# Softmax tile granularity in attention: half-width probability tiles in five slots, with both exponentials taken straight from PSUM

A Trainium2 kernel in raw Bass, reviewed for correctness before it was run.

## The reference

~~~python
import numpy as np
import jax
import jax.numpy as jnp
def _softmax(x, axis=-1):
    return jax.nn.softmax(x, axis=axis)
def _gelu(x):
    return jax.nn.gelu(x, approximate=True)
def _silu(x):
    return jax.nn.silu(x)
def _sigmoid(x):
    return jax.nn.sigmoid(x)
def _layernorm(x, axis=-1, eps=1e-05):
    m = jnp.mean(x, axis=axis, keepdims=True)
    v = jnp.var(x, axis=axis, keepdims=True)
    return (x - m) / jnp.sqrt(v + eps)
def _scatter_add(tgt, idx, src, axis=0):
    return tgt.at[idx].add(src)
def _segment_sum(src, seg, n):
    return jax.ops.segment_sum(src, seg, n)
kernel_name = 'mk_seq_preln_d1_jaxref_r4_43890f'
def setup_inputs(seed: int=0):
    np.random.seed(seed)
    _w = jnp.asarray
    def _L0_attn_setup():
        import jax, jax.numpy as jnp
        import numpy as np
        HEADS = 32
        key = jax.random.key(seed)
        ks = jax.random.split(key, 5)
        H = 1024
        B, S = (2, 512)
        w_scale = 1.0 / np.sqrt(H)
        return {'x': jax.random.normal(ks[0], (B, S, H), dtype=jnp.float32), 'attn_qkvw': jax.random.normal(ks[1], (H, 3 * H), dtype=jnp.float32) * w_scale, 'attn_qkvb': jax.random.normal(ks[2], (3 * H,), dtype=jnp.float32) * 0.02, 'attn_ow': jax.random.normal(ks[3], (H, H), dtype=jnp.float32) * w_scale, 'attn_ob': jax.random.normal(ks[4], (H,), dtype=jnp.float32) * 0.02}
    _L0_attn_in = _L0_attn_setup()
    def _L0_ffn_setup():
        import jax, jax.numpy as jnp
        import numpy as np
        D = 1024
        F = 2752
        B, S = (4, 512)
        key = jax.random.key(seed)
        k_x, k_g, k_u, k_d = jax.random.split(key, 4)
        scale = 0.02
        return {'x': jax.random.normal(k_x, (B, S, D), dtype=jnp.float32), 'W_gate': jax.random.normal(k_g, (F, D), dtype=jnp.float32) * scale, 'W_up': jax.random.normal(k_u, (F, D), dtype=jnp.float32) * scale, 'W_down': jax.random.normal(k_d, (D, F), dtype=jnp.float32) * scale}
    _L0_ffn_in = _L0_ffn_setup()
    _d = {'L0_attn_x': _L0_attn_in['x'], 'L0_attn_attn_qkvw': _L0_attn_in['attn_qkvw'], 'L0_attn_attn_qkvb': _L0_attn_in['attn_qkvb'], 'L0_attn_attn_ow': _L0_attn_in['attn_ow'], 'L0_attn_attn_ob': _L0_attn_in['attn_ob'], 'L0_ffn_W_gate': _L0_ffn_in['W_gate'], 'L0_ffn_W_up': _L0_ffn_in['W_up'], 'L0_ffn_W_down': _L0_ffn_in['W_down']}
    _x0 = _d['L0_attn_x']
    _d['L0_attn_x'] = jax.random.normal(jax.random.fold_in(jax.random.key(seed), 1), (2, 1024, 1024), dtype=_x0.dtype)
    del _x0
    return _d
def reference(L0_attn_x, L0_attn_attn_qkvw, L0_attn_attn_qkvb, L0_attn_attn_ow, L0_attn_attn_ob, L0_ffn_W_gate, L0_ffn_W_up, L0_ffn_W_down):
    def _L0_attn_ref(x, attn_qkvw, attn_qkvb, attn_ow, attn_ob):
        import jax, jax.numpy as jnp
        import numpy as np
        HEADS = 32
        B, S, H = x.shape
        hd = H // HEADS
        scale = 1.0 / np.sqrt(hd)
        qkv = x @ attn_qkvw + attn_qkvb
        qkv = qkv.reshape(B, S, 3, HEADS, hd)
        q = jnp.transpose(qkv[:, :, 0], (0, 2, 1, 3))
        k = jnp.transpose(qkv[:, :, 1], (0, 2, 1, 3))
        v = jnp.transpose(qkv[:, :, 2], (0, 2, 1, 3))
        scores = jnp.einsum('bhqd,bhkd->bhqk', q, k) * scale
        probs = jax.nn.softmax(scores, axis=-1)
        ctx = jnp.einsum('bhqk,bhkd->bhqd', probs, v)
        ctx = jnp.transpose(ctx, (0, 2, 1, 3)).reshape(B, S, H)
        return ctx @ attn_ow + attn_ob
    def _L0_ffn_ref(x, W_gate, W_up, W_down):
        import jax, jax.numpy as jnp
        import numpy as np
        D = 1024
        F = 2752
        B, S = (4, 512)
        out_shape = x.shape[:-1] + (W_down.shape[0],)
        xt = x.reshape(-1, x.shape[-1])
        up = xt @ W_up.T
        gate = jax.nn.silu(xt @ W_gate.T)
        y = gate * up @ W_down.T
        return y.reshape(out_shape)
    x = L0_attn_x
    x = x + _L0_attn_ref(_layernorm(x, axis=-1), L0_attn_attn_qkvw, L0_attn_attn_qkvb, L0_attn_attn_ow, L0_attn_attn_ob)
    x = x + _L0_ffn_ref(_layernorm(x, axis=-1), L0_ffn_W_gate, L0_ffn_W_up, L0_ffn_W_down)
    return x
_drawn_inputs = setup_inputs
def setup_inputs(seed=0):
    import zlib
    import numpy as np
    out = dict(_drawn_inputs(seed))
    spreads = {}
    factors = {'L0_attn_attn_qkvb': 2.756, 'L0_attn_attn_ob': 2.815}
    for name, (base, spread) in spreads.items():
        noise = np.random.default_rng([zlib.crc32(name.encode()), seed]).standard_normal(out[name].shape)
        drawn = base * np.exp(spread * noise) if base else spread * noise
        out[name] = jnp.asarray(drawn.astype(out[name].dtype))
    for name, factor in factors.items():
        out[name] = (out[name] * factor).astype(out[name].dtype)
    return out
~~~

## The kernel before

This version passed the check below.

Parts that the change does not touch are left out, as marked.

~~~python
import concourse.bass as bass
from concourse import mybir
from contextlib import ExitStack
B, S, H, HEADS, HD, F = 2, 1024, 1024, 32, 32, 2752
P = 128
KT = H // P
TT = S // P
NF = (F + P - 1) // P
FL = F - (NF - 1) * P
GH = 8
NG = HEADS // GH
ALL = B * HEADS
VW = 66
NPU = 3
LAG = 1
PAIRS = ALL * TT
MOVED = 20
LEAD = 48
PACE = 3
AHEAD = 11
EPS = 1e-5
SCALE = HD ** -0.5
POOL_PL = (1, 4, 6)
NU = NF - 1
CH = NF // 2
DP = TT // 2 * B
AHEAD_G = 5
RING = 7
NW = 3 * NG
FIRST = [(0,), (1,), (2, 3), (4, 5), (6, 7)]
PARTS = [[(0, 0)], [(1, 1), (0, 1), (0, 0)], [(1, 1), (0, 1)], [(0, 1), (0, 0)], [(1, 1), (0, 1), (0, 0), (1, 0)], [(1, 0)], [(1, 1)]]
TAKEN = [0, 2, 4, 6, 8, 10, 11, 11, 11]
TAKEN_4 = [0, 2, 4, 6, 7, 9, 11, 11, 11]
PLACE = [(0, 1, 2, 3, 4, 5, 6), (1, 2, 4)]
WHOLE = (0, 3, 5, 6)
def schedule():
# ... lines 37 to 42 left out
    follow = {}
    def due():
        clock[0] += 1
        for d in later:
            d[0] -= 1
        for d in [d for d in later if d[0] <= 0]:
            later.remove(d)
            step(*d[1])
            for units, s in follow.get(d[1][0], lambda *a: ())(*d[1][1:]):
                defer(units, *s)
    def until(*s):
        while s not in made:
            due()
# ... lines 56 to 325 left out
    rest, pend, sums, parts = [], [], [], []
    def context(j, t, half):
        if t == 0 and half == 0:
            while ("v", j // GH, TT - 1, KT - 1) not in made:
# ... lines 330 to 333 left out
            step("u", j, half)
            if half == 1:
                defer(2, "ust", j)
                if j % 4 == 3:
                    sums.append(j // 4)
    def inverse(c):
        until("ust", 4 * c + 3)
        step("zin", c)
        defer(6 if c < B * KT - 1 else 4, "zinv", c)
    last = 2 * PAIRS
    current = None
    for u in range(last):
        j, t, half = u // 16, u // 2 % TT, u % 2
        if u % 16 == 0:
            load_stack(j + 2)
        if u % 34 == 20 and u < 34 * TT:
            step("sload", u // 34)
            for h in range(2):
                defer(8 + 8 * h, "sstat", u // 34, h)
        if u == 34 * TT + 8:
# ... lines 354 to 360 left out
                defer(16 + 16 * n, "xbo", n)
        if sums and u % 4 == 2:
            c = sums.pop(0)
            inverse(c)
            parts += [(u + 9, c, 0), (u + 40, c, 1)]
        if parts and u >= parts[0][0]:
            _, c, h = parts.pop(0)
            until("rst", c)
            defer(1, "cin", c, h)
        if half == 0:
            if t == 0:
                until("mst", j)
            step("p", j, t)
            rest.append((j, t))
            if len(rest) > 1:
                pend.append(rest.pop(0))
                step("pl", *pend[-1])
            current = pend.pop(0) if len(pend) > LAG else None
        n = u + 2 * AHEAD
        if n < last:
            scores(n // 16, n // 2 % TT, n % 2)
        due()
        if current:
            context(*current, half)
        fill((u + 1) / 2)
    while rest:
        pend.append(rest.pop(0))
        step("pl", *pend[-1])
    while pend:
        j, t = pend.pop(0)
        for half in range(2):
            context(j, t, half)
            due()
    c = sums.pop(0)
    inverse(c)
    for h in range(2):
        defer(7 + h, "cin", c, h)
    run(bg)
    run(project(1))
    while later:
        due()
    feed_forward(step)
# ... lines 403 to 521 left out
def of_qk(c, what, half):
    return (c * 2 + what) * 2 + half + 1
def of_tile(j, t, half):
    return (j * TT + t) * 2 + half + 1
def of_split(i):
    return 4 * (i + 1)
def of_weights_of(i):
# ... lines 529 to 563 left out
def of_combined(m):
    q, f = divmod(m, CH)
    return sum(CH * (len(p) - 1) for p in PARTS[:q]) + (f + 1) * (len(PARTS[q]) - 1)
def of_y_part(block, j):
    return {"x": j, "z": DP + 2 * j, "u": DP + 2 * j + 1, "y": 3 * DP + j}[block] + 1
def of_pair_hi(n, i):
    return 4 * (i + 1) if n == 2 else 16 + 6 * (i + 1)
def of_pair(n, i):
    return 4 * (i + 1) if n == 2 else 16 + 8 * (i + 1)
def of_pair_tile(j, t):
    return j * TT + t + 1
def on_pool(n):
    return n % TT in POOL_PL and n // TT < ALL - 1
def pool_lows(n):
    heads = min(n // TT, ALL - 1)
    return heads * len(POOL_PL) + (sum(m < n % TT for m in POOL_PL) if heads < ALL - 1 else 0)
class Line:
    def __init__(self, engine, sems):
        self.engine, self.sems, self.passed = engine, sems, {}
    def wait_ge(self, name, n):
        if n > self.passed.get(name, 0):
            self.passed[name] = n
            self.engine.wait_ge(self.sems[name], n)
SEMS = ["d_const", "d_idt", "d_w", "g_wh", "a_wh", "v_wl", "p_tr", "a_xh", "v_xl", "v_st", "v_var", "a_sd", "v_rq", "v_n", "d_s", "v_ss",
        "p_v", "a_vh", "v_vl", "p_qk", "a_qh", "v_ql", "d_stg0", "d_stg1", "d_st0", "d_st1", "d_st2",
# ... lines 589 to 592 left out
        "p_g", "a_x", "v_po", "a_sl", "v_h", "g_hs", "v_ms", "g_t", "a_th", "v_tl", "a_sh", "v_sl", "a_dx", "v_dp", "g_y", "d_out", "p_y", "v_one", "g_one"] + [f"d_x{t}" for t in range(4)] + [f"d_t{i}" for i in range(CH)] + [f"d_a{q}" for q in range(7)]
SEMS += [f"d_wo{half}{n}" for half in range(2) for n in range(2)]
SEMS += ["d_wk0", "d_wk1", "d_ws0", "d_ws1", "d_bk"] + [f"d_b{q}" for q in range(7)] + [f"d_h{i}" for i in range(3)] + [f"d_yi{i}" for i in range(4)] + [f"d_n{t}" for t in range(TT)]
def program(nc, x, wqkv, bqkv, wo, bo, wgu, wt, wd, ident, out):
    f32, f32r = mybir.dt.float32, mybir.dt.float32r
    ALU, ACT, AX = mybir.AluOpType, mybir.ActivationFunctionType, mybir.AxisListType
    ctx = ExitStack()
    with ctx:
        s = {name: ctx.enter_context(nc.semaphore(name)) for name in SEMS}
        pp = ctx.enter_context(nc.psum_tensor("pp", [P, 2, 512], f32))
        ps = [pp[:, 0, :], pp[:, 1, :]] + [ctx.enter_context(nc.psum_tensor(f"ps{i}", [P, 512], f32)) for i in range(2, 8)]
        def sb(name, shape, dt=f32):
            return ctx.enter_context(nc.sbuf_tensor(name, shape, dt))
        base = -(-nc.sbuf_base // 32) * 32
        xh = sb("xh", [P, KT, S], f32r)
        xl = sb("xl", [P, KT, S], f32r)
        idt = sb("idt", [P, P])
        bqkv_c = sb("bqkv_c", [P, 3 * KT])
        mv = sb("mv", [P, 4, TT, 2])
        st6 = sb("st6", [P, TT, 12])
# ... lines 613 to 617 left out
        zone = nc.sbuf_base + (base - nc.sbuf_base) % 1024
        def at(name, kb, shape, dt=f32, start=None):
            return nc.alloc_sbuf_tensor_at(name, shape, dt, offset=(zone if start is None else start) + int(1024 * kb))
        wh = at("wh", 0, [P, 2, KT, 256], f32r)
        wl = at("wl", 16, [P, 2, KT, 256], f32r)
        wraw = at("wraw", 32, [P, KT, 256])
        stg = [at(f"stg{i}", 40 + 4 * i, [P, 2, 512], f32r) for i in range(2)]
        qst = [at(f"qst{i}", 48 + 8 * i, [P, S], f32r) for i in range(3)]
        kst = [at(f"kst{i}", 52 + 8 * i, [P, S], f32r) for i in range(3)]
        pu = [at(f"pu{i}", 72 + 8 * i, [P, 2, 512]) for i in range(NPU)]
        pl = [at(f"pl{i}", 72 + 8 * i, [P, 2, 512], f32r) for i in range(NPU)]
        phs = [at(f"ph{i}", (76, 84, 149, 32)[i], [P, 2, 512], f32r) for i in range(NPU + 1)]
        def ph_of(j, t):
            i = (of_pair_tile(j, t) - 1) % NPU
            return phs[i + (i == NPU - 1 and j >= MOVED)]
        uu = [at(f"uu{i}", 92 + 4 * i, [65, S]) for i in range(2)]
        mh = at("mh", 100, [TT, 2, P], f32r)
        ml = at("ml", 101, [TT, 2, P], f32r)
        vt = [at(f"vt{i}", (102, 118.5)[i], [P, TT, GH, VW], f32r) for i in range(2)]
        ca, cb, cr = ([at(f"{n}{i}", (135, 72)[i] + k, [P, 512]) for i in range(2)] for n, k in (("ca", 0), ("cb", 2), ("cr", 4)))
        ch, cl = ([at(f"{n}{i}", (135, 72)[i] + k, [P, 512], f32r) for i in range(2)] for n, k in (("ch", 2), ("cl", 4)))
        ln_x = [at(f"ln_x{i}", 80 + 4 * i, [P, H]) for i in range(4)]
        ln_n = [at(f"ln_n{i}", (40, 44, 120, 124)[i], [P, H]) for i in range(4)]
        ln_s = at("ln_s", 141, [P, H])
# ... lines 642 to 676 left out
        def internal(name, shape):
            return nc.dram_tensor(name, shape, f32, kind="Internal").ap()
# ... lines 679 to 689 left out
        plan = schedule()
        def halves(half):
            return slice(512 * half, 512 * half + 512)
        def tile_of(t):
            return slice(P * t, P * t + P)
        def tile_at(m):
# ... lines 696 to 730 left out
        def pe_program(e):
            pe = Line(e, s)
            freed = {}
            def claim(bank, name, n):
# ... lines 735 to 737 left out
                return ps[bank]
            def product3(dst, ah, al, bh, bl, k, last):
                e.matmul(dst, ah, bh, start=(k == 0), stop=False)
                e.matmul(dst, al, bh, start=False, stop=False)
                return e.matmul(dst, ah, bl, start=False, stop=last)
            for step in plan:
                what, *at_ = step
                if what == "tr":
# ... lines 746 to 751 left out
                        src = ln_n[t % 4]
                        if t >= 2:
                            pe.wait_ge("v_xl", of_tr(n, t - 2, g))
                    else:
                        bk_t, src = tr_bank(n, t, g), turn[n][t]
                        if t >= 2:
                            pe.wait_ge("a_e", of_pair_hi(n, t // 2 - 1))
                            pe.wait_ge("v_e", of_pair(n, t // 2 - 1))
                        elif n == 2:
                            pe.wait_ge("a_p", PAIRS)
                            pe.wait_ge("v_mx", of_tile(ALL - 1, TT - 1, 1))
                            pe.wait_ge("v_ml", ALL)
                            if 2 * t in freed:
                                pe.wait_ge(*freed[2 * t])
                                pe.wait_ge(*freed[2 * t + 1])
                        else:
                            pe.wait_ge("a_u", 2 * ALL)
                            pe.wait_ge("v_o", of_o(B * TT - 1, 1))
                    pe.wait_ge("d_idt", 16)
# ... lines 771 to 774 left out
                elif what == "v":
# ... lines 776 to 781 left out
                    if g == 0 and t == 0 and k % 2 == 0:
                        pe.wait_ge("v_wl", k // 2 + 1)
                    z, w = tile_of(t), 3 * g % 2
                    i = product3(bk[:, 0:256], xh[:, k, z], xl[:, k, z], wh[:, w, k, :], wl[:, w, k, :], k, k == KT - 1)
# ... lines 786 to 798 left out
                elif what == "a":
# ... lines 800 to 802 left out
                    bk_a = claim(bank_of[step], "v_mx", of_tile(j, t, half))
                    e.matmul(bk_a[:, :], qst[j % 3][:, tile_of(t)], kst[j % 3][:, halves(half)],
                             start=True, stop=True).then_inc(s["p_a"], 1)
                elif what == "mrow":
                    j, = at_
                    pe.wait_ge("v_mm", j + 1)
                    bk_a = claim(bank_of[step], "v_ml", j + 1)
                    e.transpose(bk_a[0:TT, 0:P], mm[:, j % 2, :], idt[:, :]).then_inc(s["p_m"], 1)
                elif what == "p":
                    j, t = at_
                    if t == 0:
                        pe.wait_ge(f"d_m{j % 2}", 32 * (j // 2 + 1))
                    pe.wait_ge("a_p", of_pair_tile(j, t) - 1)
                    e.matmul(pp[:, 0, :], kst[j % 3][:, tile_of(t)], qst[j % 3][:, halves(0)], start=True, stop=True)
                    e.matmul(pp[:, 1, :], kst[j % 3][:, tile_of(t)], qst[j % 3][:, halves(1)],
                             start=True, stop=True).then_inc(s["p_st"], 1)
                elif what == "ctx":
                    j, t, half = at_
                    n = of_pair_tile(j, t)
                    bk_c = ps[4 + half]
                    vv = vt[j // GH % 2][:, t, j % GH, 0:65]
                    if t == 0:
                        pe.wait_ge("a_u", 2 * (j - 1) + half + 1)
                        pe.wait_ge("v_vl", of_v(j // GH, TT - 1))
                        pe.wait_ge("v_one", 2)
                    pe.wait_ge("a_ph", n)
                    e.matmul(bk_c[0:65, :], vv, ph_of(j, t)[:, half, :], start=(t == 0), stop=False)
                    if on_pool(n - 1):
                        pe.wait_ge("g_pl", pool_lows(n))
                    else:
                        pe.wait_ge("v_pl", n - pool_lows(n))
                    e.matmul(bk_c[0:65, :], vv, pl[(n - 1) % NPU][:, half, :], start=False, stop=(t == TT - 1)).then_inc(s["p_pv"], 1)
                elif what == "o":
                    n, half, k = at_
                    sl, z = n % 3, halves(half)
                    if k == 0:
                        pe.wait_ge(f"d_ct{sl}", 32 * (n // 3 + 1))
                        bk = claim(bank_of["o", n, half], "v_o", of_o(n, half))
                    pe.wait_ge(f"d_wo{half}{k // 4}", 64)
                    i = product3(bk[:, :], ct[sl][:, 0, k, :], ct[sl][:, 1, k, :], xh[:, k, z], xl[:, k, z], k, k == KT - 1)
                    if k == KT - 1:
# ... lines 844 to 890 left out
        def act_program(e):
            act = Line(e, s)
            for what, *at_ in plan:
# ... lines 894 to 902 left out
                elif what == "whi" and at_[0] < 2:
                    i, n = at_
                    act.wait_ge("d_w", 16 * (i + 1))
                    e.activation(wh[:, i, 2 * n:2 * n + 2], wraw[:, 2 * n:2 * n + 2, :], ACT.Copy).then_inc(s["a_wh"], 1)
                elif what == "trh":
                    n, t, g = at_
# ... lines 909 to 914 left out
                    act.wait_ge("p_tr", of_tr(n, t, g))
                    e.activation(xh[:, 4 * g:4 * g + 4, tile_of(t)], bk[:, :].rearrange("p (k c) -> p k c", k=4), ACT.Copy).then_inc(s["a_xh"], 1)
                elif what == "vh":
                    g, t = at_
                    act.wait_ge("p_v", of_v(g, t))
                    if g >= 2:
                        act.wait_ge("p_pv", of_tile(GH * (g - 1) - 1, TT - 1, 1))
                    else:
                        act.wait_ge("p_tr", of_tr(0, TT - 1, 1) if g else 0)
                    src = ps[bank_of["v", g, t]][:, 0:256].rearrange("p (h d) -> p h d", d=HD)
                    e.activation(vt[g % 2][:, t, :, 0:HD], src, ACT.Copy).then_inc(s["a_vh"], 1)
                elif what == "qh":
                    c, kind, half = at_
                    n = of_qk(c, kind, half)
                    sl = (n - 1) % 2
                    act.wait_ge("p_qk", n)
                    act.wait_ge("d_const", 16)
                    act.wait_ge("p_tr", of_tr(c // KT, TT - 1, 1))
                    act.wait_ge(f"d_stg{sl}", 32 * ((n - 1) // 2))
                    bias = bqkv_c[:, KT * kind + c % KT:KT * kind + c % KT + 1]
                    e.activation(stg[sl][:, 0, :], ps[bank_of["qk", c, kind, half]][:, :], ACT.Identity, bias=bias).then_inc(s["a_qh"], 1)
                elif what == "ones":
                    act.wait_ge("v_n", of_norm(0, TT - 1))
                elif what == "p":
                    j, t = at_
                    n = of_pair_tile(j, t)
                    sl = (n - 1) % NPU
                    act.wait_ge("p_st", n)
                    act.wait_ge("p_pv", 2 * (n - NPU))
                    e.activation(pu[sl][:, :, :], pp[:, :, :], ACT.Exp, scale=SCALE).then_inc(s["a_p"], 1)
                    if j >= MOVED:
                        act.wait_ge("v_wl", of_split(NW - 1))
                    act.wait_ge("a_p", n)
                    e.activation(ph_of(j, t)[:, :, :], pu[sl][:, :, :], ACT.Copy).then_inc(s["a_ph"], 1)
                elif what == "u":
                    j, half = at_
                    act.wait_ge("p_pv", of_tile(j, TT - 1, half))
                    act.wait_ge(f"d_u{j % 2}", 48 * (j // 2))
                    e.activation(uu[j % 2][:, halves(half)], ps[4 + half][0:65, :], ACT.Copy).then_inc(s["a_u"], 1)
                elif what == "ch":
                    c, half = at_
                    n = of_part(c, half)
                    i = int(n == 2 * B * KT)
# ... lines 958 to 963 left out
                elif what == "ohi":
                    i, = at_
                    act.wait_ge("d_o", 16 * (i + 1))
                    act.wait_ge("d_os", 32 * i)
                    e.activation(ohi[:, :, :], oraw[:, :, :], ACT.Copy).then_inc(s["a_oh"], 1)
                elif what == "e":
                    n, i = at_
# ... lines 971 to 975 left out
                    for q, m, g in moves:
                        act.wait_ge("p_tr", of_tr(n, 2 * i + m, g))
                        src = tr_bank(n, m, g)[:, :].rearrange("p (k c) -> p k c", k=4)
                        to = eh[WHOLE.index(q)][:, :, :] if n == 3 and q in (5, 6) else part[q]
                        e.activation(to, src, ACT.Copy).then_inc(s["a_e"], 1)
                    if n == 3:
                        for k, q in enumerate((0, 3)):
                            act.wait_ge("v_e", of_pair(n, i) - 7)
                            e.activation(eh[k][:, :, :], part[q], ACT.Copy).then_inc(s["a_e"], 1)
                elif what == "bhi":
                    b, m = at_
# ... lines 987 to 993 left out
                    for i in range(2):
                        z = slice(2 * i, 2 * i + 2)
                        e.activation(bh[q][:, z, :], block_raw(b, m)[:, z, :], ACT.Copy).then_inc(s["a_bh"], 1)
                elif what == "gsp":
                    u, q = at_
# ... lines 999 to 1003 left out
                    if n < RING:
                        act.wait_ge("p_o", of_o(B * TT - (3, 1)[n > 4], 1))
                    e.activation(gh[n % RING][:, :, :], gu_operand(u, q), ACT.Copy).then_inc(s["a_gh"], 1)
                elif what == "g":
                    u, q = at_
# ... lines 1009 to 1042 left out
        def dve_program(e):
# ... lines 1044 to 1060 left out
            for what, *at_ in plan:
# ... lines 1062 to 1102 left out
                elif what == "nnorm":
# ... lines 1104 to 1107 left out
                    e.tensor_scalar(src[:, :], src[:, :], mv[:, n, r, 0:1], rq[:, n, r:r + 1],
                                    ALU.subtract, ALU.mult).then_inc(s["v_n"], 1)
                elif what == "trl":
                    n, t, g = at_
                    bk = ps[bank_of["tr", n, t, g]] if n == 1 else ps[2 * (t % 2) + g]
                    dve.wait_ge("a_xh", of_tr(n, t, g))
                    z, k = tile_of(t), slice(4 * g, 4 * g + 4)
                    e.tensor_tensor(xl[:, k, z], bk[:, :].rearrange("p (k c) -> p k c", k=4), xh[:, k, z], ALU.subtract).then_inc(s["v_xl"], 1)
                elif what == "wlo":
                    i, n = at_
                    sl, z = i % 2, slice(2 * n, 2 * n + 2)
                    dve.wait_ge(*of_wh(i, n))
                    e.tensor_tensor(wl[:, sl, z], wraw[:, z, :], wh[:, sl, z], ALU.subtract).then_inc(s["v_wl"], 1)
                elif what == "vl":
                    g, t = at_
                    dve.wait_ge("a_vh", of_v(g, t))
                    src = ps[bank_of["v", g, t]][:, 0:256].rearrange("p (h d) -> p h d", d=HD)
                    hi, lo = vt[g % 2][:, t, :, 0:HD], vt[g % 2][:, t, :, HD:2 * HD]
                    e.tensor_tensor(lo, src, hi, ALU.subtract).then_inc(s["v_vl"], 1)
                elif what == "ql":
                    c, kind, half = at_
# ... lines 1129 to 1132 left out
                    e.scalar_tensor_tensor(stg[sl][:, 1, :], ps[bank_of["qk", c, kind, half]][:, :], bias, stg[sl][:, 0, :],
                                           ALU.add, ALU.subtract).then_inc(s["v_ql"], 1)
                elif what == "ones":
                    dve.wait_ge("p_tr", of_tr(0, TT - 1, 1))
                    for i in range(2):
                        e.memset(vt[i][:, :, :, 64:65].bitcast(f32), 1.0).then_inc(s["v_one"], 1)
                elif what == "a":
                    j, t, half = at_
                    dve.wait_ge("p_a", of_tile(j, t, half))
                    e.reduce_max(mx[:, j % 2, t, half:half + 1], ps[bank_of["a", j, t, half]][:, :], AX.X).then_inc(s["v_mx"], 1)
                elif what == "mm":
                    j, = at_
                    dve.wait_ge("v_mx", of_tile(j, TT - 1, 1))
                    e.reduce_max(mm[:, j % 2, :], mx[:, j % 2, :, :], AX.X).then_inc(s["v_mm"], 1)
                elif what == "mrow":
                    j, = at_
                    bk = ps[bank_of["mrow", j]]
                    dve.wait_ge("p_m", j + 1)
                    dve.wait_ge(f"d_m{j % 2}", 32 * (j // 2))
                    e.tensor_copy(mh[:, j % 2, :], bk[0:TT, 0:P]).then_inc(s["v_mh"], 1)
                    dve.wait_ge("v_mh", j + 1)
                    e.tensor_tensor(ml[:, j % 2, :], bk[0:TT, 0:P], mh[:, j % 2, :], ALU.subtract).then_inc(s["v_ml"], 1)
                elif what == "pl":
                    j, t = at_
                    n = of_pair_tile(j, t)
                    sl = (n - 1) % NPU
                    if not on_pool(n - 1):
                        dve.wait_ge("a_ph", n)
                        e.tensor_tensor(pl[sl][:, :, :], pu[sl][:, :, :], ph_of(j, t)[:, :, :], ALU.subtract).then_inc(s["v_pl"], 1)
                elif what == "zinv":
                    c, = at_
                    dve.wait_ge(f"d_z{c % 2}", 16 * (c // 2 + 1))
                    e.reciprocal(zt[c % 2][:, :], zt[c % 2][:, :]).then_inc(s["v_r"], 1)
                elif what == "cdiv":
                    c, half = at_
                    if c == B * KT - 1:
                        dve.wait_ge(f"d_c{half}", 96 if half else 96 * of_part(c, half))
                        e.tensor_tensor(ca[half][:, :], ca[half][:, :], cb[half][:, :], ALU.add).then_inc(s["v_cs"], 1)
                        dve.wait_ge("v_cs", 2 * half + 1)
                        e.tensor_tensor(ca[half][:, :], ca[half][:, :], cr[half][:, :], ALU.mult).then_inc(s["v_cs"], 1)
                elif what == "cl":
# ... lines 1174 to 1177 left out
                    bias = bqkv_c[:, 2 * KT + c % KT:2 * KT + c % KT + 1]
                    e.scalar_tensor_tensor(cl[i][:, :], ca[i][:, :], bias, ch[i][:, :], ALU.add, ALU.subtract).then_inc(s["v_cl"], 1)
                elif what == "olo":
                    i, = at_
                    dve.wait_ge("a_oh", i + 1)
                    e.tensor_tensor(olo[:, :, :], oraw[:, :, :], ohi[:, :, :], ALU.subtract).then_inc(s["v_ol"], 1)
                elif what == "osum":
                    n, half = at_
                    z = halves(half)
                    dve.wait_ge("p_o", of_o(n, half))
                    dve.wait_ge("g_xr", n + 1)
                    e.tensor_tensor(xr[n % 3][:, z], ps[bank_of["o", n, half]][:, :], xr[n % 3][:, z], ALU.add).then_inc(s["v_o"], 1)
                elif what == "e":
                    n, i = at_
# ... lines 1192 to 1196 left out
                    dve.wait_ge("a_e", copied + 3)
                    e.tensor_tensor(part[3], b12, part[0], ALU.subtract).then_inc(s["v_e"], 1)
                    dve.wait_ge("a_e", copied + 4)
                    e.tensor_tensor(part[2], b22, part[2], ALU.subtract).then_inc(s["v_e"], 1)
                    dve.wait_ge("v_e", first + 1)
                    e.tensor_tensor(part[1], b22, part[3], ALU.subtract).then_inc(s["v_e"], 1)
                    dve.wait_ge("v_e", first + 3)
                    e.scalar_tensor_tensor(part[4], b21, -1.0, part[1], ALU.mult, ALU.add).then_inc(s["v_e"], 1)
                    if n == 3:
                        e.tensor_tensor(el[2][:, :, :], b21, eh[2][:, :, :], ALU.subtract).then_inc(s["v_e"], 1)
                        e.tensor_tensor(el[3][:, :, :], b22, eh[3][:, :, :], ALU.subtract).then_inc(s["v_e"], 1)
                        for k, q in enumerate((0, 3)):
                            dve.wait_ge("a_e", copied + 5 + k)
                            e.tensor_tensor(el[k][:, :, :], part[q], eh[k][:, :, :], ALU.subtract).then_inc(s["v_e"], 1)
                elif what == "blo":
                    b, m = at_
                    q = PLACE[b][m]
                    for i in range(2):
                        z = slice(2 * i, 2 * i + 2)
                        dve.wait_ge("a_bh", of_block(b, m) - 1 + i)
                        e.tensor_tensor(bl[q][:, z, :], block_raw(b, m)[:, z, :], bh[q][:, z, :], ALU.subtract).then_inc(s["v_bl"], 1)
                elif what == "gsp":
                    u, q = at_
# ... lines 1220 to 1272 left out
                elif what == "hsp":
                    v, = at_
                    dve.wait_ge("a_sh", v + 1)
                    e.tensor_tensor(sl_[v % 3][:, :, :], sraw[v % 3][:, :, :], sh[v % 3][:, :, :], ALU.subtract).then_inc(s["v_sl"], 1)
                elif what == "tsp":
                    m, = at_
                    a = m % (2 * CH)
                    dve.wait_ge("a_th", m + 1)
                    e.tensor_tensor(tl[a][:, :], traw[a][:, :], th[a][:, :], ALU.subtract).then_inc(s["v_tl"], 1)
                elif what == "y":
                    v, = at_
# ... lines 1284 to 1307 left out
        def pool_program(e):
# ... lines 1309 to 1314 left out
            for what, *at_ in plan:
                if what == "whi" and at_[0] >= 2:
                    i, n = at_
                    sl, z = i % 2, slice(2 * n, 2 * n + 2)
                    pool.wait_ge("d_w", 16 * (i + 1))
                    pool.wait_ge(*of_kept(i - 2))
                    g, kind = divmod(i - 2, 3)
                    if kind == 0:
                        pool.wait_ge("p_v", of_v(g, TT - 1))
                    else:
                        pool.wait_ge("p_qk", of_qk(2 * g + 1, kind - 1, 1))
                    e.tensor_scalar(wh[:, sl, z], wraw[:, z, :], 1.0, 0.0, ALU.mult, ALU.add).then_inc(s["g_wh"], 1)
                elif what == "pl":
                    j, t = at_
                    n = of_pair_tile(j, t)
                    sl = (n - 1) % NPU
                    if on_pool(n - 1):
                        pool.wait_ge("a_ph", n)
                        e.tensor_tensor(pl[sl][:, :, :], pu[sl][:, :, :], ph_of(j, t)[:, :, :], ALU.subtract).then_inc(s["g_pl"], 1)
                elif what == "cdiv":
                    c, half = at_
                    n = of_part(c, half)
                    if n < 2 * B * KT - 1:
                        pool.wait_ge("d_c0", 96 * n)
                        e.tensor_tensor(ca[0][:, :], ca[0][:, :], cb[0][:, :], ALU.add).then_inc(s["g_cs"], 1)
                        pool.wait_ge("g_cs", 2 * n - 1)
                        e.tensor_tensor(ca[0][:, :], ca[0][:, :], cr[0][:, :], ALU.mult).then_inc(s["g_cs"], 1)
                elif what == "xbo":
# ... lines 1343 to 1346 left out
                elif what == "gs":
                    u, = at_
                    if u % NF < NU:
# ... lines 1350 to 1359 left out
                        pool.wait_ge("g_s", of_weights(u, 0))
                        e.tensor_tensor(a21, a11, a21, ALU.subtract).then_inc(s["g_s"], 1)
                        e.tensor_tensor(s1, s0, a11, ALU.subtract).then_inc(s["g_s"], 1)
                elif what == "gs4":
                    u, = at_
                    s1 = gs[u % 2][1][:, :, :]
                    pool.wait_ge("g_s", of_weights(u, 2))
                    pool.wait_ge("v_gl", of_operand(u, 1))
                    e.tensor_tensor(s1, graw[u % 2][:, 0, 4:8, :], s1, ALU.subtract).then_inc(s["g_s"], 1)
                elif what == "hs":
                    g, = at_
# ... lines 1371 to 1379 left out
                    e.tensor_tensor(s1, z0, z1, ALU.add).then_inc(s["g_hs"], 1)
                    e.tensor_tensor(s3, y0, z0, ALU.subtract).then_inc(s["g_hs"], 1)
                    pool.wait_ge("g_hs", 4 * g + 1)
                    e.tensor_tensor(s2, s1, y0, ALU.subtract).then_inc(s["g_hs"], 1)
                    pool.wait_ge("g_hs", 4 * g + 3)
                    e.tensor_tensor(s4, y1, s2, ALU.subtract).then_inc(s["g_hs"], 1)
                elif what == "tadd":
                    m, = at_
# ... lines 1388 to 1402 left out
        def sp_program(e):
# ... lines 1404 to 1407 left out
            for what, *at_ in plan:
# ... lines 1409 to 1420 left out
                elif what == "nload":
                    n, t = at_
                    if n == 1:
                        if t in (3, 4):
                            sp.wait_ge(f"d_stg{t - 3}", 32 * (of_qk(KT - 1, 1, 1) // 2))
                        elif t > 4:
                            sp.wait_ge("p_tr", of_tr(1, t - 5, 1))
                        elif t == 2:
                            sp.wait_ge("v_ss", TT)
                        elif t == 1:
                            sp.wait_ge("p_pv", of_tile(MOVED - 1, TT - 1, 1))
                        src = x[1, tile_of(t), :]
                    else:
                        if t >= 2:
                            sp.wait_ge("p_tr", of_tr(n, t - 2, 1))
                        elif n == 3:
                            sp.wait_ge("p_tr", of_tr(2, TT - 2 + t, 1))
                        else:
                            sp.wait_ge("d_cs", 32 * of_part(B * KT - 1, 1))
                            sp.wait_ge("p_st", PAIRS)
                            sp.wait_ge("p_a", of_tile(ALL - 1, TT - 1, 1))
                            sp.wait_ge("p_pv", of_tile(ALL - 1, TT - 1, 1))
                            for i in range(2):
                                sp.wait_ge(f"d_u{i}", 48 * ALL // 2)
                                sp.wait_ge(f"d_m{i}", 32 * ALL // 2)
                        r = tile_at(t) + TT * (n - 2)
                        if n == 2:
                            sp.wait_ge(f"d_ys{r % 3}", 16 * (r // 3 + 1))
                        else:
                            for i in range(3):
                                sp.wait_ge(f"d_ys{i}", 16 * len(range(i, B * TT, 3)))
                        src = y_d[n - 2, tile_of(tile_at(t)), :]
                    copy(turn[n][t][:, :], src, f"d_n{t}")
                elif what == "wload":
                    i, = at_
                    sp.wait_ge("v_wl", of_split(i - 1) if i else 0)
                    g, kind = divmod(i % NW, 3)
                    copy(wraw[:, :, :], wqkv[(2, 0, 1)[kind], g], "d_w")
                elif what == "wst":
                    i, n = at_
                    z = slice(2 * n, 2 * n + 2)
                    sp.wait_ge("v_wl", i * 4 + n + 1)
                    for part, src in enumerate((wh, wl)):
                        copy(w_d[part, i, :, z, :], src[:, i % 2, z], f"d_wk{i % 2}")
                elif what == "wpair":
                    i, n = at_
                    z = slice(2 * n, 2 * n + 2)
                    sp.wait_ge(*of_kept(i - NW))
                    sp.wait_ge(*of_kept(NW - 2 + i % 2))
                    g, kind = divmod(i - 2, 3)
                    if kind == 0:
# ... lines 1472 to 1479 left out
                    sl = (n - 1) % 2
                    sp.wait_ge("v_ql", n)
                    for part in range(2):
                        copy((q_d, k_d)[kind][part, tile_of(c), halves(half)], stg[sl][:, part, :], f"d_stg{sl}")
                elif what == "stack":
                    j, = at_
                    m = of_qk(j // 4, 1, 1)
                    sp.wait_ge("d_stg0", 32 * (m // 2))
                    sp.wait_ge("d_stg1", 32 * (m // 2))
                    sp.wait_ge("p_st", of_pair_tile(j - 3, TT - 1) if j >= 3 else 0)
                    rows = slice(HD * j, HD * j + HD)
                    for r, (qp, kp) in enumerate(((0, 0), (0, 1), (1, 0))):
                        copy(qst[j % 3][HD * r:HD * r + HD, :], q_d[qp, rows, :], f"d_st{j % 3}")
                        copy(kst[j % 3][HD * r:HD * r + HD, :], k_d[kp, rows, :], f"d_st{j % 3}")
                    if j >= 3:
                        sp.wait_ge("g_one", 9)
                        copy(qst[j % 3][96:98, :], qst[j % 3][98:100, :], f"d_st{j % 3}")
                elif what == "mst":
                    j, = at_
# ... lines 1499 to 1517 left out
                elif what == "cin":
# ... lines 1519 to 1522 left out
                    if i:
                        sp.wait_ge("p_pv", of_tile(ALL - 1, TT - 1, 1))
                    else:
                        sp.wait_ge("d_cs", 32 * (n - 1))
# ... lines 1527 to 1697 left out
def kernel(L0_attn_x, L0_attn_attn_qkvw, L0_attn_attn_qkvb, L0_attn_attn_ow, L0_attn_attn_ob,
# ... lines 1699 to 1719 left out
    args = [nc.dram_tensor(f"in_{n}", a.shape, mybir.dt.from_np(a.dtype), kind="ExternalInput").ap() for n, a in arrays.items()]
    args.append(nc.dram_tensor("out_0", (B, S, H), mybir.dt.float32, kind="ExternalOutput").ap())
# ... lines 1722 to 1725 left out
~~~

## The change

The attention inner loop moves from pairs of 512-column score tiles to single ones. Each half has its own score matmul into bank 0 or 1, its own slot out of five, and its own low-part subtraction on VectorE or GpSimd. ScalarE evaluates Exp twice from the same PSUM bank, once to fp32 (`pu`) and once to float32r (`ph`), so it no longer waits for its own first result before making the high part. The compact slots occupy 72 to 92 KiB, which removes the `MOVED` relocation and its waits.

~~~diff
--- before.py
+++ after.py
@@ -10,18 +10,16 @@
 GH = 8
 NG = HEADS // GH
 ALL = B * HEADS
 VW = 66
-NPU = 3
-LAG = 1
-PAIRS = ALL * TT
-MOVED = 20
+NPU = 5
+LAG = 3
 LEAD = 48
 PACE = 3
 AHEAD = 11
 EPS = 1e-5
 SCALE = HD ** -0.5
-POOL_PL = (1, 4, 6)
+POOL_PL = (1, 4, 7, 10, 13)
 NU = NF - 1
 CH = NF // 2
 DP = TT // 2 * B
 AHEAD_G = 5
@@ -339,10 +337,9 @@
     def inverse(c):
         until("ust", 4 * c + 3)
         step("zin", c)
         defer(6 if c < B * KT - 1 else 4, "zinv", c)
-    last = 2 * PAIRS
-    current = None
+    last = 2 * ALL * TT
     for u in range(last):
         j, t, half = u // 16, u // 2 % TT, u % 2
         if u % 16 == 0:
             load_stack(j + 2)
@@ -366,32 +363,28 @@
         if parts and u >= parts[0][0]:
             _, c, h = parts.pop(0)
             until("rst", c)
             defer(1, "cin", c, h)
-        if half == 0:
-            if t == 0:
-                until("mst", j)
-            step("p", j, t)
-            rest.append((j, t))
-            if len(rest) > 1:
-                pend.append(rest.pop(0))
-                step("pl", *pend[-1])
-            current = pend.pop(0) if len(pend) > LAG else None
+        if t == 0:
+            until("mst", j)
+        step("p", j, t, half)
+        rest.append((j, t, half))
+        if len(rest) > 1:
+            pend.append(rest.pop(0))
+            step("pl", *pend[-1])
         n = u + 2 * AHEAD
         if n < last:
             scores(n // 16, n // 2 % TT, n % 2)
         due()
-        if current:
-            context(*current, half)
+        if len(pend) > LAG:
+            context(*pend.pop(0))
         fill((u + 1) / 2)
     while rest:
         pend.append(rest.pop(0))
         step("pl", *pend[-1])
     while pend:
-        j, t = pend.pop(0)
-        for half in range(2):
-            context(j, t, half)
-            due()
+        context(*pend.pop(0))
+        due()
     c = sums.pop(0)
     inverse(c)
     for h in range(2):
         defer(7 + h, "cin", c, h)
@@ -569,15 +562,13 @@
 def of_pair_hi(n, i):
     return 4 * (i + 1) if n == 2 else 16 + 6 * (i + 1)
 def of_pair(n, i):
     return 4 * (i + 1) if n == 2 else 16 + 8 * (i + 1)
-def of_pair_tile(j, t):
-    return j * TT + t + 1
 def on_pool(n):
-    return n % TT in POOL_PL and n // TT < ALL - 1
+    return n % 16 in POOL_PL and n // 16 < ALL - 1
 def pool_lows(n):
-    heads = min(n // TT, ALL - 1)
-    return heads * len(POOL_PL) + (sum(m < n % TT for m in POOL_PL) if heads < ALL - 1 else 0)
+    heads = min(n // 16, ALL - 1)
+    return heads * len(POOL_PL) + (sum(m < n % 16 for m in POOL_PL) if heads < ALL - 1 else 0)
 class Line:
     def __init__(self, engine, sems):
         self.engine, self.sems, self.passed = engine, sems, {}
     def wait_ge(self, name, n):
@@ -598,10 +589,9 @@
     ALU, ACT, AX = mybir.AluOpType, mybir.ActivationFunctionType, mybir.AxisListType
     ctx = ExitStack()
     with ctx:
         s = {name: ctx.enter_context(nc.semaphore(name)) for name in SEMS}
-        pp = ctx.enter_context(nc.psum_tensor("pp", [P, 2, 512], f32))
-        ps = [pp[:, 0, :], pp[:, 1, :]] + [ctx.enter_context(nc.psum_tensor(f"ps{i}", [P, 512], f32)) for i in range(2, 8)]
+        ps = [ctx.enter_context(nc.psum_tensor(f"ps{i}", [P, 512], f32)) for i in range(8)]
         def sb(name, shape, dt=f32):
             return ctx.enter_context(nc.sbuf_tensor(name, shape, dt))
         base = -(-nc.sbuf_base // 32) * 32
         xh = sb("xh", [P, KT, S], f32r)
@@ -623,14 +613,11 @@
         wraw = at("wraw", 32, [P, KT, 256])
         stg = [at(f"stg{i}", 40 + 4 * i, [P, 2, 512], f32r) for i in range(2)]
         qst = [at(f"qst{i}", 48 + 8 * i, [P, S], f32r) for i in range(3)]
         kst = [at(f"kst{i}", 52 + 8 * i, [P, S], f32r) for i in range(3)]
-        pu = [at(f"pu{i}", 72 + 8 * i, [P, 2, 512]) for i in range(NPU)]
-        pl = [at(f"pl{i}", 72 + 8 * i, [P, 2, 512], f32r) for i in range(NPU)]
-        phs = [at(f"ph{i}", (76, 84, 149, 32)[i], [P, 2, 512], f32r) for i in range(NPU + 1)]
-        def ph_of(j, t):
-            i = (of_pair_tile(j, t) - 1) % NPU
-            return phs[i + (i == NPU - 1 and j >= MOVED)]
+        pu = [at(f"pu{i}", 72 + 4 * i, [P, 512]) for i in range(NPU)]
+        pl = [at(f"pl{i}", 72 + 4 * i, [P, 512], f32r) for i in range(NPU)]
+        ph = [at(f"ph{i}", 74 + 4 * i, [P, 512], f32r) for i in range(NPU)]
         uu = [at(f"uu{i}", 92 + 4 * i, [65, S]) for i in range(2)]
         mh = at("mh", 100, [TT, 2, P], f32r)
         ml = at("ml", 101, [TT, 2, P], f32r)
         vt = [at(f"vt{i}", (102, 118.5)[i], [P, TT, GH, VW], f32r) for i in range(2)]
@@ -757,9 +744,9 @@
                         if t >= 2:
                             pe.wait_ge("a_e", of_pair_hi(n, t // 2 - 1))
                             pe.wait_ge("v_e", of_pair(n, t // 2 - 1))
                         elif n == 2:
-                            pe.wait_ge("a_p", PAIRS)
+                            pe.wait_ge("a_ph", of_tile(ALL - 1, TT - 1, 1))
                             pe.wait_ge("v_mx", of_tile(ALL - 1, TT - 1, 1))
                             pe.wait_ge("v_ml", ALL)
                             if 2 * t in freed:
                                 pe.wait_ge(*freed[2 * t])
@@ -808,31 +795,31 @@
                     pe.wait_ge("v_mm", j + 1)
                     bk_a = claim(bank_of[step], "v_ml", j + 1)
                     e.transpose(bk_a[0:TT, 0:P], mm[:, j % 2, :], idt[:, :]).then_inc(s["p_m"], 1)
                 elif what == "p":
-                    j, t = at_
+                    j, t, half = at_
+                    n = of_tile(j, t, half)
                     if t == 0:
                         pe.wait_ge(f"d_m{j % 2}", 32 * (j // 2 + 1))
-                    pe.wait_ge("a_p", of_pair_tile(j, t) - 1)
-                    e.matmul(pp[:, 0, :], kst[j % 3][:, tile_of(t)], qst[j % 3][:, halves(0)], start=True, stop=True)
-                    e.matmul(pp[:, 1, :], kst[j % 3][:, tile_of(t)], qst[j % 3][:, halves(1)],
+                        pe.wait_ge("v_one", 2)
+                    pe.wait_ge("a_ph", n - 2)
+                    e.matmul(ps[(n - 1) % 2][:, :], kst[j % 3][:, tile_of(t)], qst[j % 3][:, halves(half)],
                              start=True, stop=True).then_inc(s["p_st"], 1)
                 elif what == "ctx":
                     j, t, half = at_
-                    n = of_pair_tile(j, t)
-                    bk_c = ps[4 + half]
+                    n = of_tile(j, t, half)
+                    bk_c, sl = ps[4 + half], (n - 1) % NPU
                     vv = vt[j // GH % 2][:, t, j % GH, 0:65]
                     if t == 0:
                         pe.wait_ge("a_u", 2 * (j - 1) + half + 1)
                         pe.wait_ge("v_vl", of_v(j // GH, TT - 1))
-                        pe.wait_ge("v_one", 2)
                     pe.wait_ge("a_ph", n)
-                    e.matmul(bk_c[0:65, :], vv, ph_of(j, t)[:, half, :], start=(t == 0), stop=False)
+                    e.matmul(bk_c[0:65, :], vv, ph[sl][:, :], start=(t == 0), stop=False)
                     if on_pool(n - 1):
                         pe.wait_ge("g_pl", pool_lows(n))
                     else:
                         pe.wait_ge("v_pl", n - pool_lows(n))
-                    e.matmul(bk_c[0:65, :], vv, pl[(n - 1) % NPU][:, half, :], start=False, stop=(t == TT - 1)).then_inc(s["p_pv"], 1)
+                    e.matmul(bk_c[0:65, :], vv, pl[sl][:, :], start=False, stop=(t == TT - 1)).then_inc(s["p_pv"], 1)
                 elif what == "o":
                     n, half, k = at_
                     sl, z = n % 3, halves(half)
                     if k == 0:
@@ -935,18 +922,15 @@
                     e.activation(stg[sl][:, 0, :], ps[bank_of["qk", c, kind, half]][:, :], ACT.Identity, bias=bias).then_inc(s["a_qh"], 1)
                 elif what == "ones":
                     act.wait_ge("v_n", of_norm(0, TT - 1))
                 elif what == "p":
-                    j, t = at_
-                    n = of_pair_tile(j, t)
-                    sl = (n - 1) % NPU
+                    j, t, half = at_
+                    n = of_tile(j, t, half)
+                    bk, sl = ps[(n - 1) % 2], (n - 1) % NPU
                     act.wait_ge("p_st", n)
-                    act.wait_ge("p_pv", 2 * (n - NPU))
-                    e.activation(pu[sl][:, :, :], pp[:, :, :], ACT.Exp, scale=SCALE).then_inc(s["a_p"], 1)
-                    if j >= MOVED:
-                        act.wait_ge("v_wl", of_split(NW - 1))
-                    act.wait_ge("a_p", n)
-                    e.activation(ph_of(j, t)[:, :, :], pu[sl][:, :, :], ACT.Copy).then_inc(s["a_ph"], 1)
+                    act.wait_ge("p_pv", n - NPU)
+                    e.activation(pu[sl][:, :], bk[:, :], ACT.Exp, scale=SCALE).then_inc(s["a_p"], 1)
+                    e.activation(ph[sl][:, :], bk[:, :], ACT.Exp, scale=SCALE).then_inc(s["a_ph"], 1)
                 elif what == "u":
                     j, half = at_
                     act.wait_ge("p_pv", of_tile(j, TT - 1, half))
                     act.wait_ge(f"d_u{j % 2}", 48 * (j // 2))
@@ -1152,14 +1136,14 @@
                     e.tensor_copy(mh[:, j % 2, :], bk[0:TT, 0:P]).then_inc(s["v_mh"], 1)
                     dve.wait_ge("v_mh", j + 1)
                     e.tensor_tensor(ml[:, j % 2, :], bk[0:TT, 0:P], mh[:, j % 2, :], ALU.subtract).then_inc(s["v_ml"], 1)
                 elif what == "pl":
-                    j, t = at_
-                    n = of_pair_tile(j, t)
+                    j, t, half = at_
+                    n = of_tile(j, t, half)
                     sl = (n - 1) % NPU
                     if not on_pool(n - 1):
                         dve.wait_ge("a_ph", n)
-                        e.tensor_tensor(pl[sl][:, :, :], pu[sl][:, :, :], ph_of(j, t)[:, :, :], ALU.subtract).then_inc(s["v_pl"], 1)
+                        e.tensor_tensor(pl[sl][:, :], pu[sl][:, :], ph[sl][:, :], ALU.subtract).then_inc(s["v_pl"], 1)
                 elif what == "zinv":
                     c, = at_
                     dve.wait_ge(f"d_z{c % 2}", 16 * (c // 2 + 1))
                     e.reciprocal(zt[c % 2][:, :], zt[c % 2][:, :]).then_inc(s["v_r"], 1)
@@ -1324,14 +1308,14 @@
                     else:
                         pool.wait_ge("p_qk", of_qk(2 * g + 1, kind - 1, 1))
                     e.tensor_scalar(wh[:, sl, z], wraw[:, z, :], 1.0, 0.0, ALU.mult, ALU.add).then_inc(s["g_wh"], 1)
                 elif what == "pl":
-                    j, t = at_
-                    n = of_pair_tile(j, t)
+                    j, t, half = at_
+                    n = of_tile(j, t, half)
                     sl = (n - 1) % NPU
                     if on_pool(n - 1):
                         pool.wait_ge("a_ph", n)
-                        e.tensor_tensor(pl[sl][:, :, :], pu[sl][:, :, :], ph_of(j, t)[:, :, :], ALU.subtract).then_inc(s["g_pl"], 1)
+                        e.tensor_tensor(pl[sl][:, :], pu[sl][:, :], ph[sl][:, :], ALU.subtract).then_inc(s["g_pl"], 1)
                 elif what == "cdiv":
                     c, half = at_
                     n = of_part(c, half)
                     if n < 2 * B * KT - 1:
@@ -1426,19 +1410,17 @@
                         elif t > 4:
                             sp.wait_ge("p_tr", of_tr(1, t - 5, 1))
                         elif t == 2:
                             sp.wait_ge("v_ss", TT)
-                        elif t == 1:
-                            sp.wait_ge("p_pv", of_tile(MOVED - 1, TT - 1, 1))
                         src = x[1, tile_of(t), :]
                     else:
                         if t >= 2:
                             sp.wait_ge("p_tr", of_tr(n, t - 2, 1))
                         elif n == 3:
                             sp.wait_ge("p_tr", of_tr(2, TT - 2 + t, 1))
                         else:
                             sp.wait_ge("d_cs", 32 * of_part(B * KT - 1, 1))
-                            sp.wait_ge("p_st", PAIRS)
+                            sp.wait_ge("p_st", of_tile(ALL - 1, TT - 1, 1))
                             sp.wait_ge("p_a", of_tile(ALL - 1, TT - 1, 1))
                             sp.wait_ge("p_pv", of_tile(ALL - 1, TT - 1, 1))
                             for i in range(2):
                                 sp.wait_ge(f"d_u{i}", 48 * ALL // 2)
@@ -1485,9 +1467,9 @@
                     j, = at_
                     m = of_qk(j // 4, 1, 1)
                     sp.wait_ge("d_stg0", 32 * (m // 2))
                     sp.wait_ge("d_stg1", 32 * (m // 2))
-                    sp.wait_ge("p_st", of_pair_tile(j - 3, TT - 1) if j >= 3 else 0)
+                    sp.wait_ge("p_st", of_tile(j - 3, TT - 1, 1) if j >= 3 else 0)
                     rows = slice(HD * j, HD * j + HD)
                     for r, (qp, kp) in enumerate(((0, 0), (0, 1), (1, 0))):
                         copy(qst[j % 3][HD * r:HD * r + HD, :], q_d[qp, rows, :], f"d_st{j % 3}")
                         copy(kst[j % 3][HD * r:HD * r + HD, :], k_d[kp, rows, :], f"d_st{j % 3}")
~~~

## The check

The check is the build for the chip, then a run in the instruction-level simulator with its race detector on. The run must end, and the outputs must be finite and agree with the reference within bounds. The ways it can end:

A. it passes
B. a data race: two accesses to the same memory (SBUF, PSUM or DRAM) that nothing orders, a PSUM bank conflict among them
C. a semaphore race: a wait that different increments can meet, or an increment or clear that is not ordered with a wait and can change what the wait sees
D. deadlock or hang: instructions wait on each other for ever, whether the build finds the cycle, the simulator stops, or the run times out
E. NaN or inf turns up in an output or on the way
F. wrong values: finite, but they differ from the reference by more than the check allows
G. a read of memory that was never written or still holds another tile's data, or an access out of bounds
H. the build refuses the kernel: no space, an operand or instruction that the hardware rules do not allow, or a check of the builder such as low-precision accumulation
I. the chip stops the program with an error

## The review, before the run

**Slot memory.** `pu` and `pl` share `72 + 4 * i` and `ph` sits at `74 + 4 * i`, each 2 KiB. Five slots end at 92, exactly where `uu` starts. The old layout already covered 72–92, plus 149 or 32, so no address is newly claimed. The overlaps with `ln_x` (80–96) and with `ca[1]`, `cb[1]` and `cr[1]` keep their old orderings. The `ln_x` reads precede the transposes and hence the first score. The last `cin` waits for `p_pv` of the final tile.

**Slot reuse.** Tile n uses slot `(n - 1) % 5`, and ScalarE waits `act.wait_ge("p_pv", n - NPU)`. The context step of n-5 reads `ph` and `pl` after waiting `a_ph` and `v_pl` or `g_pl`. One wait therefore covers the PE reads and the in-place subtraction.

**Plan order and deadlock.** At iteration u the plan emits p(u), then pl(u-1), then context(u-4), because `len(pend) > LAG` holds with four entries.
- Exp(u) needs context(u-5), emitted one iteration earlier.
- p(u) needs Exp(u-2), and context(u-4) needs pl(u-4) from iteration u-3.
- Every wait in the changed loop points backwards in one common order. The context lag matches the old pair version, and the tail drains four tiles in the same order.

**PSUM banks 0 and 1.** The wait `pe.wait_ge("a_ph", n - 2)` protects bank `(n-1) % 2`. Both Exp reads of tile n-2 precede that increment on ScalarE, and neighbouring tiles use the other bank. The first two tiles have no effective `a_ph` wait, as the old first pair had none on `a_p`; earlier transposes are ordered through the projections. The later `tr` for n == 2 waits for all 1024 `a_ph` increments.

**Is `pu` ready on `a_ph` alone?** VectorE and GpSimd read `pu`, written by the Exp that increments `a_p`, yet wait only for `a_ph`. The old explicit `a_p` wait is gone. The Trainium skill's PSUM page says ScalarE's queue is strict FIFO and that updates attached to engine instructions fire on completion. The passing code already relies on ordered completion: `hs` issues two GpSimd instructions on `g_hs` and waits for the first count, and `bhi` does likewise with `a_bh`. The second Exp does not read `pu`, so no same-engine read-after-write remains.

**Counts.** `p_st`, `a_p` and `a_ph` now reach 64·8·2 = 1024, as `p_a` and `p_pv` already did. `stack` waits for `of_tile(j - 3, TT - 1, 1)` = 16(j-2), and `nload` for 1024. `on_pool(n - 1)` uses u % 16, five tiles per head. `pool_lows(n)` includes tile n itself, so `g_pl` and `n - pool_lows(n)` for `v_pl` are exact; the last head stays wholly on VectorE.

**`v_one`.** The wait moves from the context step to p at t == 0, earlier on the same engine, so it still covers the ones column. It could deadlock if `ones` were planned after the first `pl` on VectorE. The visible attention loop does not emit it, and it depends only on batch 0 transposes.

**Numerics.** The same Exp on the same input gives `pu` and its rounded `ph`, so the residual is unchanged in meaning. Bank 4 or 5 still holds one accumulation group per half.

**Operands.** One matmul writes 512 fp32, one bank. Eight separate banks replace `pp` plus six. VectorE's two SBUF inputs start at the same partition.

**Least trust.** The removed `nload` wait for n == 1, t == 1 is the weakest place. It was tied to `MOVED`, when the third high slot lived at 149. Nothing in the softmax uses 149 now, so the wait has lost its purpose. The definition of `turn` is not shown, however, and a later SP copy might have leaned on that `p_pv` value. References to removed names in the elided lines cannot be excluded either.

A 0.80, B 0.08, C 0.02, D 0.03, E 0.01, F 0.02, G 0.01, H 0.03, I 0.00

Forecast: A.

## The result

The version passed the check. It also gave the right result on a Trainium2 chip.

## An earlier try

An earlier version of this change read memory that it had not written, or went out of bounds:

~~~text
RuntimeError: Attempt to read data for psum tensor ps4 (id: 5) accessed memory that's partially uninitialized
~~~

From that version to this one:

~~~diff
--- before.py
+++ after.py
@@ -801,30 +801,30 @@
                     if t == 0:
                         pe.wait_ge(f"d_m{j % 2}", 32 * (j // 2 + 1))
                         pe.wait_ge("v_one", 2)
                     pe.wait_ge("a_ph", n - 2)
                     e.matmul(ps[(n - 1) % 2][:, :], kst[j % 3][:, tile_of(t)], qst[j % 3][:, halves(half)],
                              start=True, stop=True).then_inc(s["p_st"], 1)
                 elif what == "ctx":
                     j, t, half = at_
                     n = of_tile(j, t, half)
-                    bk, sl = ps[4 + half], (n - 1) % NPU
+                    bk_c, sl = ps[4 + half], (n - 1) % NPU
                     vv = vt[j // GH % 2][:, t, j % GH, 0:65]
                     if t == 0:
                         pe.wait_ge("a_u", 2 * (j - 1) + half + 1)
                         pe.wait_ge("v_vl", of_v(j // GH, TT - 1))
                     pe.wait_ge("a_ph", n)
-                    e.matmul(bk[0:65, :], vv, ph[sl][:, :], start=(t == 0), stop=False)
+                    e.matmul(bk_c[0:65, :], vv, ph[sl][:, :], start=(t == 0), stop=False)
                     if on_pool(n - 1):
                         pe.wait_ge("g_pl", pool_lows(n))
                     else:
                         pe.wait_ge("v_pl", n - pool_lows(n))
-                    e.matmul(bk[0:65, :], vv, pl[sl][:, :], start=False, stop=(t == TT - 1)).then_inc(s["p_pv"], 1)
+                    e.matmul(bk_c[0:65, :], vv, pl[sl][:, :], start=False, stop=(t == TT - 1)).then_inc(s["p_pv"], 1)
                 elif what == "o":
                     n, half, k = at_
                     sl, z = n % 3, halves(half)
                     if k == 0:
                         pe.wait_ge(f"d_ct{sl}", 32 * (n // 3 + 1))
                         bk = claim(bank_of["o", n, half], "v_o", of_o(n, half))
                     pe.wait_ge(f"d_wo{half}{k // 4}", 64)
                     i = product3(bk[:, :], ct[sl][:, 0, k, :], ct[sl][:, 1, k, :], xh[:, k, z], xl[:, k, z], k, k == KT - 1)
                     if k == KT - 1:
~~~

## Why

**What was risky.** One pair tile with two banks became two single tiles, and the second ScalarE pass now reads PSUM. Every release that meant "bank read once" had to become "bank read twice".

**Banks 0 and 1.** The score of tile n overwrites `ps[(n - 1) % 2]`, last read by both exponentials of tile n-2. The guard is `pe.wait_ge("a_ph", n - 2)`, and `a_ph` is the increment on the later of those two. Keeping the old name `a_p` there would free the bank after the first Exp, while the second may still be reading it: a race (not run). The later transposes for `n == 2` got the same correction, from `a_p` to `a_ph`.

**Slots.** A slot is 4 KiB: `pu` and `pl` at `72 + 4 * i`, `ph` at `74 + 4 * i`. The fifth ends at 92, where `uu` begins. ScalarE refills after `act.wait_ge("p_pv", n - NPU)`. That increment sits on the second context matmul, which reads `pl`. The first one, which reads `ph`, is earlier on the same PE.

**Lag against slots.** At trip u the plan emits p(u), pl(u-1) and context(u-4). Exp(u) needs context(u-5), emitted one trip earlier. With two slots and the same `LAG`, PE would hold p(u+2) before context(u-2). p(u+2) waits for Exp(u), and Exp(u) waits for context(u-2): a deadlock (not run).

**`pu` seen through `a_ph`.** VectorE and GpSimd wait only for `a_ph`, though `pu` was written by the Exp before it. This rests on ScalarE completing in order, and the race detector accepted it. The removed `act.wait_ge("a_p", n)` served a Copy that read `pu`; the second Exp reads PSUM instead.

**Counts.** Each of `p_st`, `a_p` and `a_ph` ends at 64·8·2 = 1024. GpSimd takes 5·63 = 315 low parts and VectorE 709. `on_pool(n - 1)` and `pool_lows(n)` use the same modulus, 16. A modulus of 8 left in either would make the `g_pl` and `v_pl` targets miscount (not run).

**Numerics.** `pl` is `pu - ph`, so the two context matmuls add up to `pu` up to rounding, whatever rounding `ph` received.

**What the earlier try decides.** It differs in the lines shown only by a name: the context step bound its bank to `bk` instead of `bk_c`. It failed with "Attempt to read data for psum tensor ps4 (id: 5) accessed memory that's partially uninitialized".

`bk` is live across plan steps. The `"o"` step binds it only under `if k == 0:` and uses it for every later k; the `"v"` step also passes `bk[:, 0:256]` to `product3` with a running k. In the earlier try, a context step between two k's of such a group would move the remaining matmuls to bank 4 or 5.

The context matmuls write only `bk_c[0:65, :]`. An accumulation over 128 rows of `ps4` would therefore meet rows no context step wrote, which fits "partially". The abandoned bank would also miss its remaining products. With `bk_c` the projection keeps its bank, and the run passes.

**Not settled.** The message names the tensor, not the instruction, so the projection matmul as the reader is inferred. Which projection was interrupted is not shown. Nothing shown measures speed, or says which rule the race detector used for `pu`.

## On a chip

A simulator pass leaves open whether the chip's timing respects every bank release, since the Trainium skill's PSUM page says two engines on one bank and quadrant at the same time raise an error and can return wrong data. Here the result shown includes a right answer on a Trainium2 chip. One right answer does not cover every timing.

## The review in hindsight

The forecast was right. The deciding step was "Both Exp reads of tile n-2 precede that increment on ScalarE", together with the count that Exp(u) needs context(u-5), "emitted one iteration earlier". Those close the bank and slot questions, and the doubt about `pu` on `a_ph` was rightly raised and rightly left as a small risk.

One check is missing, though the name it concerns is unchanged from the passing version. On the context banks it says only "Bank 4 or 5 still holds one accumulation group per half". It did not check which name holds the bank between steps. The printed `"o"` step binds `bk` only at `k == 0`, so whether the context step writes `bk` or `bk_c` decides if an interrupted projection keeps its bank. The earlier try failed on that very name. The version reviewed has `bk_c`, so the gap did not change the answer.

The place of least trust, the removed `nload` wait, turned out harmless in the run.

## What to carry to other kernels

In a generator that interleaves steps of several accumulation groups, list the Python names that live across steps, such as a bank bound only at `k == 0`, and check that no other branch rebinds them while such a group is open. When a second pass starts to read a PSUM bank, check that every release of that bank waits for the completion of every reader; here both readers are on ScalarE, so the later one's semaphore was used. When tiles are split, redo slots against lag and every modulus and total with numbers.
